# A change to a kernel

A Trainium2 kernel in raw Bass. Each change is traced through the code before it is run; then its result is given, and at the end why.

## The inputs

From the reference program:

~~~python
kernel_name = 'mk_vit_tower_postln_d1_tok_img1024_r4_4dbc27'
~~~

The reference program's inputs, by name, type and shape:

~~~text
x: float32 [8, 3, 256, 256]
L0_tok_scharr: float32 [2, 1, 3, 3]
L0_attn_Wq: float32 [256, 256]
L0_attn_bq: float32 [256]
L0_attn_Wk: float32 [256, 256]
L0_attn_bk: float32 [256]
L0_attn_Wv: float32 [256, 256]
L0_attn_bv: float32 [256]
L0_ffn_Wr: float32 [256, 8]
L0_ffn_W1: float32 [8, 256, 1024]
L0_ffn_W2: float32 [8, 1024, 256]
~~~

## The kernel

This version passes the check below. Parts that the changes do not touch are left out, as marked.

~~~python
from contextlib import ExitStack
import numpy as np
import concourse.bass as bass
from concourse import mybir
P = 128
ALU = mybir.AluOpType
ACT = mybir.ActivationFunctionType
AX_X = mybir.AxisListType.X
F32 = mybir.dt.float32
F32R = mybir.dt.float32r
BF16 = mybir.dt.bfloat16
U32 = mybir.dt.uint32
GRAY = (0.2989, 0.587, 0.114)
# ... lines 14 to 17 left out
def vit_tower_kernel(
# ... lines 19 to 22 left out
    bq: bass.AP,
    Wk: bass.AP,
    bk: bass.AP,
    Wv: bass.AP,
    bv: bass.AP,
    Wr: bass.AP,
# ... lines 29 to 31 left out
):
    B, CH, S, D = x.shape
    E, _, F = W1.shape
    DC, SC, FC = D // P, S // P, F // P
    T = B * S
    CAP = int(CAP_FACTOR * T / E)
    TAPS = 3
    REACH = P + 2
    SPAN = P + 4
    PAD_COLS = D + TAPS - 1
# ... lines 42 to 44 left out
    SCALE = float(D) ** -0.5
# ... lines 46 to 48 left out
    with ExitStack() as ctx:
        def sb(name, shape, dt=F32):
            return ctx.enter_context(nc.sbuf_tensor(name, shape, dt))
        def sem(name):
            return ctx.enter_context(nc.semaphore(name))
        bank = [ctx.enter_context(nc.psum_tensor(f"bank{i}", [P, 512], F32)) for i in range(8)]
        BIAS_OUT = 64
        ident = sb("ident", [P, P])
# ... lines 57 to 59 left out
        TAP_COLS = 2 * TAPS * TAPS
        taps = sb("taps", [1, TAP_COLS])
        one_row = sb("one_row", [1, P])
        half_taps = sb("half_taps", [P, TAP_COLS])
        rank = sb("rank", [P, SC, E])
        token_id = sb("token_id", [P, T // P], U32)
        minus_half = sb("minus_half", [P, 4])
# ... lines 67 to 76 stand in the diff
        key_bias = sb("key_bias", [P, DC])
        bias_dot = sb("bias_dot", [P, 1])
        VG, XG, VCOLS = D, D + E, D + 2 * E + 2
        side = sb("side", [P, DC, VCOLS - D])
        const_gate = sb("const_gate", [P, E])
        WCOLS = DC * F + FC * D
        PIECE = WCOLS // 4
# ... lines 84 to 96 left out
        wqk_hi, wqk_lo = halves(3 * DC * S, DC, D)
        wvT_hi, wvT_lo = halves(3 * DC * S + DC * D, DC, VCOLS)
        GRAY_AT = 3 * DC * S + DC * (D + VCOLS)
        gray_hi, gray_lo = [t[:, GRAY_AT:GRAY_AT + 2 * SC * PAD_COLS].rearrange("p (b s d) -> p b s d", b=2, s=SC)
                            for t in (attn_hi, attn_lo)]
        assert GRAY_AT + 2 * SC * PAD_COLS <= WCOLS
        BAND = TAPS * 2 * SPAN
        assert 2 * PIECE + BAND <= WCOLS
        band_hi, band_lo = [t[:, 0, 2 * PIECE:2 * PIECE + BAND].rearrange("p (t f n) -> p t f n", t=TAPS, f=2)
                            for t in (w_hi, w_lo)]
        PIX, MASK, EIN = 2 * CH * SC * D, TAPS * SPAN, E * NS * ROW
        assert PIX + 3 * MASK <= EIN
        images = sb("images", [P, EIN])
        tap_mask = images[:, PIX:PIX + MASK].rearrange("p (t n) -> p t n", t=TAPS)
        band = images[:, PIX + MASK:PIX + 3 * MASK].rearrange("p (t f n) -> p t f n", t=TAPS, f=2)
        pix = images[:, 0:PIX].rearrange("p (b c s d) -> p b c s d", b=2, c=CH, s=SC)
        red = sb("red", [P, 2, SC, D])
# ... lines 114 to 117 left out
        val = sb("val", [P, 2, SC, VCOLS - 2])
# ... lines 119 to 167 left out
        sums = sb("sums", [P, DC, CAP])
        slot_index = tokens_mem[:, 8 * D:8 * D + CAP]
        placed = sb("placed", [P, SC])
        def pick(b, s):
            return sums[:, s, :] if b == B - 1 else tokens_mem[:, s * CAP:(s + 1) * CAP]
        SUM_BANKS, TURNED, LAST_BANKS = (4, 5), ((2, 0), (2, D), (6, 0)), (3, 7, 4)
        y = tokens_mem[:, 0:2 * NS * D].rearrange("p (b j d) -> p b j d", b=2, j=NS)
        ystats = sb("ystats", [P, NS, 6])
        ymv = sb("ymv", [P, NS, 2])
        yve = sb("yve", [P, NS])
        ynmean = sb("ynmean", [P, NS])
        yrstd = sb("yrstd", [P, 2, NS])
        ynmr = sb("ynmr", [P, 2, NS])
        z = tokens_mem[:, 2 * NS * D:4 * NS * D].rearrange("p (b j d) -> p b j d", b=2, j=NS)
# ... lines 182 to 187 stand in the diff
        warm_ready = sem("warm_ready")
        wr_centred = sem("wr_centred")
        gate_in_ready = sem("gate_in_ready")
        tallied = sem("tallied")
        row_ready = sem("row_ready")
        taps_spread = sem("taps_spread")
        scaled_ready = sem("scaled_ready")
        part_ready = sem("part_ready")
        bias_in = sem("bias_in")
        consts_in = sem("consts_in")
        attn_w_in = sem("attn_w_in")
        wv_in = sem("wv_in")
# ... lines 200 to 208 left out
        pool_const = sem("pool_const")
        pool_step = sem("pool_step")
        dve_step = sem("dve_step")
        mask_ready = sem("mask_ready")
        band_ready = sem("band_ready")
        band_hi_ready = sem("band_hi_ready")
        band_lo_ready = sem("band_lo_ready")
        gray_hi_ready = sem("gray_hi_ready")
        gray_lo_ready = sem("gray_lo_ready")
        setup_mm = sem("setup_mm")
        setup_ev = sem("setup_ev")
        gray_ready = sem("gray_ready")
        conv_done = sem("conv_done")
        edges_ready = sem("edges_ready")
        xT_ready = sem("xT_ready")
# ... lines 224 to 235 left out
        wv_hi_ready = sem("wv_hi_ready")
        rowc_ready = sem("rowc_ready")
# ... lines 238 to 275 left out
        def _(sp):
            def load_picture(b):
                if b >= 2:
                    sp.wait_ge(gray_ready, b - 1)
                sp.dma_start(pix[:, b % 2].rearrange("p c s d -> p (c s) d"),
                             x[b].rearrange("c (s p) d -> p (c s) d", p=P)).then_inc(pix_in[b % 2], 16)
            def load_first(e):
                if e >= 2:
                    sp.wait_ge(w_lo_ready, 4 * (e - 1))
                sp.dma_start(w_raw[:, e % 2, 0:DC * F].rearrange("p (c f) -> p c f", c=DC),
                             W1[e].rearrange("(c p) f -> p c f", p=P)).then_inc(w_in[e % 2], 16)
            def load_second(e):
                sp.dma_start(w_raw[:, e % 2, DC * F:WCOLS].rearrange("p (c d) -> p c d", c=FC),
                             W2[e].rearrange("(c p) d -> p c d", p=P)).then_inc(w_in[e % 2], 16)
            def store_lone(b):
                sp.wait_ge(lone_ready, b + 1)
                sp.dma_start(out_rows[b * S:(b + 1) * S].rearrange("(s p) d -> p s d", p=P), lone[:, b % 2]
                             ).then_inc(lone_out[b % 2], 16)
            def load_rows(e):
                full = CAP // P
                sp.dma_start(ein[:, e, 0:full, :],
                             dispatched[e * CAP:e * CAP + full * P].rearrange("(j p) r -> p j r", p=P)
                             ).then_inc(ein_in[e], 16)
                sp.dma_start(ein[0:CAP - full * P, e, full, :],
                             dispatched[e * CAP + full * P:(e + 1) * CAP]).then_inc(ein_in[e], 16)
            def fill_table(k):
# ... lines 302 to 312 stand in the diff
                             ).then_inc(consts_in, 16)
            sp.dma_start(bvb[:, :], bv.rearrange("(o d) -> o d", o=1).broadcast_to([P, D])).then_inc(consts_in, 16)
            load_picture(2)
            load_picture(3)
            sp.wait_ge(pool_const, 2)
            for i in range(B + 2):
                if i < 2:
# ... lines 320 to 327 left out
                if i == L:
                    for b in range(L - 1 - TR, L - 1):
                        sp.wait_ge(rows_out[b % TR], 16 * SC * (b // TR + 1))
                    load_rows(0)
            for i in range(TR):
                sp.wait_ge(rows_out[i], 16 * SC * len(range(i, B, TR)))
            for e in (1, 0, *range(2, E)):
                if e == 0:
                    sp.wait_ge(early_turned, 1)
# ... lines 337 to 340 left out
            for i in range(2):
                sp.wait_ge(lone_out[i], 16 * (B // 2))
                sp.wait_ge(z_out[i], 16 * NS * (E // 2))
        @block.gpsimd
        def _(pool):
            steps = [0]
            def step(ins):
                steps[0] += 1
                ins.then_inc(pool_step, 1)
            def settle():
                pool.wait_ge(pool_step, steps[0])
            def link(ins):
                step(ins)
                settle()
            link(pool.memset(tap_mask[:, :, :], 0.0))
            for dy in range(TAPS):
                pool.affine_select(out=tap_mask[:, dy], in_=tap_mask[:, dy],
                                   compare_op=ALU.not_equal, fill=1.0, base=TAPS - dy,
                                   pattern=[[-1, SPAN]], channel_multiplier=1).then_inc(mask_ready, 1)
            for half in (gray_hi, gray_lo):
                step(pool.memset(half[:, :, :, 0:1].bitcast(F32), 0.0))
                step(pool.memset(half[:, :, :, PAD_COLS - 1:PAD_COLS].bitcast(F32), 0.0))
            settle()
            step(pool.memset(avg[:, :], 1.0 / D))
# ... lines 365 to 370 stand in the diff
            step(pool.memset(tri[:, :], 1.0))
            step(pool.memset(ones[:, :], 1.0))
            step(pool.memset(onehots[:, 0, :], 0.0))
            step(pool.memset(ymv[:, :, :], 1.0))
            settle()
            step(pool.affine_select(out=causal[:, S - P:S], in_=causal[:, S - P:S], compare_op=ALU.is_ge,
                                    fill=MASKED, base=0, pattern=[[-1, P]], channel_multiplier=1))
# ... lines 378 to 384 left out
            settle()
            pool.memset(minus_half[:, 0:4], -0.5).then_inc(pool_const, 1)
            def scale_rows(b):
# ... lines 388 to 391 left out
                link(pool.tensor_tensor(rstd[:, b % 2], ve[:, :], minus_half[:, 0:SC], ALU.pow))
                pool.tensor_tensor(nmr[:, b % 2], nmean[:, :], rstd[:, b % 2], ALU.mult).then_inc(rstd_ready, 1)
            def number_rows(b):
                if b >= TR:
                    pool.wait_ge(rows_out[b % TR], 16 * SC * (b // TR))
                step(pool.tensor_copy(trow[:, b % TR, :, D + 1:D + 2].bitcast(U32),
                                      token_id[:, SC * b:SC * b + SC].unsqueeze(2)))
            def scale_lone(b):
                link(pool.tensor_tensor(v2[:, :], rstd[:, b % 2], rstd[:, b % 2], ALU.mult))
                link(pool.tensor_tensor(v2n[:, :], v2[:, :], mv[:, :, 1], ALU.mult))
                link(pool.tensor_scalar(v2e[:, :], v2n[:, :], 1.0, EPS / 4, ALU.mult, ALU.add))
# ... lines 403 to 406 left out
            def gate_tokens(b):
                pool.wait_ge(rowc_ready, b + 1)
                if b >= 2:
                    pool.wait_ge(onehot_ready, b - 1)
                pool.tensor_tensor(gate_in[:, b % 2], val[:, b % 2, :, XG:XG + E],
                                   const_gate[:, :].unsqueeze(1).broadcast_to([P, SC, E]), ALU.add
                                   ).then_inc(gate_in_ready, 1)
            def tally(b):
# ... lines 415 to 417 left out
                link(pool.tensor_tensor(onehots[:, b + 1, :], onehots[:, b, :], onehot[:, b % 2, 0, :], ALU.add))
                pool.tensor_tensor(onehots[:, b + 1, :], onehots[:, b + 1, :], onehot[:, b % 2, 1, :], ALU.add
                                   ).then_inc(tallied, 1)
            def scatter(b):
                pool.wait_ge(slot_ready, b + 1)
                pool.wait_ge(factor_ready, b + 1)
                settle()
# ... lines 425 to 433 left out
            def add_blue(b):
                pool.wait_ge(blue_ready, b - 1)
                pool.wait_ge(warm_ready, b - 1)
                pool.tensor_tensor(red[:, b % 2], red[:, b % 2], pix[:, b % 2, 2], ALU.add).then_inc(gray_ready, 1)
# ... lines 438 to 455 left out
            def scale_out(e):
# ... lines 457 to 459 left out
                link(pool.tensor_tensor(yrstd[:, e % 2], yve[:, :], minus_half[:, 0:NS], ALU.pow))
                pool.tensor_tensor(ynmr[:, e % 2], ynmean[:, :], yrstd[:, e % 2], ALU.mult).then_inc(yrstd_ready, 1)
# ... lines 462 to 478 left out
            def scale_last(j):
                e, c = E - 1, slice(j, j + 1)
                pool.wait_ge(yvar_ready, E + j)
                link(pool.tensor_tensor(yrstd[:, e % 2, c], yve[:, c], minus_half[:, c], ALU.pow))
                pool.tensor_tensor(ynmr[:, e % 2, c], ynmean[:, c], yrstd[:, e % 2, c], ALU.mult
# ... lines 484 to 492 left out
        def _(act):
            def scale_blue(b):
                act.wait_ge(pix_in[b % 2], 16 * (b // 2 + 1))
                act.activation(pix[:, b % 2, 2], pix[:, b % 2, 2], ACT.Copy, scale=GRAY[2] / GRAY[0]
                               ).then_inc(blue_ready, 1)
            def gray_high(b):
                act.wait_ge(gray_ready, b + 1)
# ... lines 500 to 508 stand in the diff
                act.wait_ge(conv_done, DC * b + c + 1)
                act.activation(edges_abs[:, c].rearrange("p f s -> p (f s)"), bank[c][:, :], ACT.Abs
                               ).then_inc(edges_ready, 1)
            def tokens_high(b):
                act.wait_ge(xT_ready, b + 1)
                if b >= 2:
                    act.wait_ge(scores_done, b - 1)
                act.activation(xT_hi[:, b % 2], xT[:, b % 2], ACT.Copy).then_inc(xT_hi_ready, 1)
            def project_keys(b):
# ... lines 518 to 520 left out
                for c in range(DC):
                    ins = act.activation(yT_hi[:, c, :], bank[3][:, c * S:(c + 1) * S], ACT.Identity,
                                         bias=key_bias[:, c:c + 1])
                ins.then_inc(yT_hi_ready, 1)
            def project_values(b):
# ... lines 526 to 529 left out
                for s in range(SC):
                    act.activation(val[:, b % 2, s, :], bank[s][:, 0:VCOLS - 2], ACT.Copy)
            def row_constant(b):
                if b >= 1:
                    act.wait_ge(nbias_ready, SC * b)
                for s in range(SC):
                    ins = act.activation(rowc[:, s:s + 1], bank[s][:, VCOLS - 2:VCOLS - 1], ACT.Identity,
                                         bias=bias_dot[:, 0:1], scale=SCALE)
                ins.then_inc(rowc_ready, 1)
# ... lines 539 to 547 left out
            def prob_t(b):
# ... lines 549 to 551 left out
                act.activation(probT[:, :], bank[7][:, 0:S + P], ACT.Copy).then_inc(probT_ready, 1)
# ... lines 553 to 559 left out
            def norm_lone(b):
# ... lines 561 to 564 left out
                for s in range(SC):
                    ins = act.activation(lone[:, b % 2, s, :], trow[:, b % TR, s, 0:D], ACT.Copy,
# ... lines 567 to 574 left out
                                         accum_out=lsum[:, s:s + 1])
                ins.then_inc(lexp_ready, 1)
            def split_high(n):
                e, k = divmod(n, 4)
                c = slice(k * PIECE, (k + 1) * PIECE)
                act.wait_ge(w_in[e % 2], 32 * (e // 2 + 1))
                if e >= 2:
# ... lines 582 to 606 stand in the diff
                    gray_high(i + 1)
                project_keys(i)
                project_values(i)
                row_constant(i)
                if i + 2 < B:
                    scale_blue(i + 2)
                else:
# ... lines 614 to 618 left out
                if i < L:
                    edges(i + 1, 0)
                if i >= 1:
                    norm_rows(i - 1)
                if i < L:
                    edges(i + 1, 1)
                if i >= 1:
                    route_exp(i - 1)
                if i < L:
                    tokens_high(i + 1)
# ... lines 629 to 633 left out
            def ein_t(e):
                if e >= 2:
                    act.wait_ge(h_done, FC * (e - 1))
                for c, b in enumerate((3, 7) if e else (0, 1)):
                    act.wait_ge(einT_done, DC * e + c + 1)
                    act.activation(einT_hi[:, e % 2, c, :], bank[b][:, 0:CAP], ACT.Copy).then_inc(einT_hi_ready, 1)
# ... lines 640 to 645 left out
            def store_sums(e):
                if e >= 1:
                    act.wait_ge(turned, e)
                for c in range(DC):
# ... lines 650 to 653 left out
                    act.activation(sums[:, c, :], bank[SUM_BANKS[c]][:, 0:CAP], ACT.Copy).then_inc(sum_ready, 1)
            def norm_out(e):
# ... lines 656 to 658 left out
                for j, (_, n) in enumerate(SLOTS):
# ... lines 660 to 681 left out
            for j, (_, n) in enumerate(SLOTS):
# ... lines 683 to 687 left out
        def _(dve):
            steps = [0]
            def step(ins):
                steps[0] += 1
                ins.then_inc(dve_step, 1)
            def settle():
                dve.wait_ge(dve_step, steps[0])
            def link(ins):
                step(ins)
                settle()
            def make_gray(b):
                dve.wait_ge(pix_in[b % 2], 16 * (b // 2 + 1))
                link(dve.scalar_tensor_tensor(red[:, b % 2], pix[:, b % 2, 1], GRAY[1] / GRAY[0], pix[:, b % 2, 0],
                                              ALU.mult, ALU.add))
                dve.scalar_tensor_tensor(red[:, b % 2], pix[:, b % 2, 2], GRAY[2] / GRAY[0], red[:, b % 2],
                                         ALU.mult, ALU.add).then_inc(gray_ready, 1)
            def red_and_green(b):
                dve.wait_ge(pix_in[b % 2], 16 * (b // 2 + 1))
                dve.scalar_tensor_tensor(red[:, b % 2], pix[:, b % 2, 1], GRAY[1] / GRAY[0], pix[:, b % 2, 0],
                                         ALU.mult, ALU.add).then_inc(warm_ready, 1)
            def gray_low(b):
                dve.wait_ge(gray_hi_ready, b + 1)
                dve.tensor_tensor(gray_lo[:, b % 2, :, 1:D + 1], red[:, b % 2],
                                  gray_hi[:, b % 2, :, 1:D + 1].bitcast(F32), ALU.subtract).then_inc(gray_lo_ready, 1)
            def make_band(dx):
                dve.wait_ge(part_ready, dx + 1)
                for dy in range(1, TAPS):
                    for f in range(2):
# ... lines 716 to 722 stand in the diff
                    if dy < TAPS - 1:
                        settle()
            dve.memset(one_row[:, :], 1.0).then_inc(row_ready, 1)
            dve.memset(xT_hi[:, 0].bitcast(F32), 1.0).then_inc(still_ready, 1)
            dve.wait_ge(taps_spread, 1)
# ... lines 728 to 748 stand in the diff
                dve.wait_ge(edges_ready, DC * (b + 1))
                if b >= 2:
                    dve.wait_ge(scores_done, b - 1)
                dve.tensor_tensor(xT[:, b % 2], edges_abs[:, :, 0, :], edges_abs[:, :, 1, :], ALU.add
                                  ).then_inc(xT_ready, 1)
            def tokens_low(b):
                dve.wait_ge(xT_hi_ready, b + 1)
                dve.tensor_tensor(xT_lo[:, b % 2], xT[:, b % 2], xT_hi[:, b % 2].bitcast(F32), ALU.subtract
                                  ).then_inc(xT_lo_ready, 1)
            def split_low(n):
# ... lines 759 to 761 left out
                dve.tensor_tensor(w_lo[:, e % 2, c], w_raw[:, e % 2, c], w_hi[:, e % 2, c].bitcast(F32),
                                  ALU.subtract).then_inc(w_lo_ready, 1)
            def residual_in(b, s):
# ... lines 765 to 768 left out
                ins = dve.tensor_tensor(xb[:, b % 2, s, :], bank[2][:, s * D:(s + 1) * D], bvb[:, :], ALU.add)
                step(ins) if s < SC - 1 else ins.then_inc(xb_ready, 1)
            def keys_low(b):
                dve.wait_ge(yT_hi_ready, b + 1)
                for c in range(DC):
                    ins = dve.scalar_tensor_tensor(yT_lo[:, c, :], bank[3][:, c * S:(c + 1) * S],
                                                   key_bias[:, c:c + 1], yT_hi[:, c, :].bitcast(F32),
                                                   ALU.add, ALU.subtract)
# ... lines 777 to 779 left out
            def softmax_max(b):
# ... lines 781 to 783 left out
                for s in range(SC):
                    n = (s + 1) * P
                    dve.tensor_tensor_reduce(score[:, s, 0:n], bank[6][:, s * S:s * S + n],
                                             causal[:, S - n:S], -SCALE, -MASKED, ALU.add, ALU.min,
                                             nmax[:, s:s + 1]).then_inc(nmax_ready, 1)
                dve.wait_ge(rowc_ready, b + 1)
                for s in range(SC):
                    dve.wait_ge(nmax_ready, SC * b + s + 1)
                    dve.tensor_scalar(nbias[:, s:s + 1], nmax[:, s:s + 1], rowc[:, s:s + 1], rowc[:, s:s + 1],
                                      ALU.subtract, ALU.add).then_inc(nbias_ready, 1)
# ... lines 794 to 796 left out
            def residual(b):
                dve.wait_ge(attn_done, b + 1)
                settle()
# ... lines 800 to 802 left out
                for s, at in enumerate((7, 5)):
                    dve.scalar_tensor_tensor(resid[:, b % 2, s, :], bank[at][:, 0:D],
                                             rinv[:, b % 2, s:s + 1], xb[:, b % 2, s, :], ALU.mult, ALU.add
                                             ).then_inc(resid_ready, 1)
            def moments(b):
# ... lines 808 to 812 left out
                settle()
                for s in range(SC):
                    step(dve.bn_aggr(mv[:, s, :], stats[:, s, :]))
                settle()
                step(dve.tensor_scalar(nmean[:, :], mv[:, :, 0], -1.0, None, ALU.mult))
                dve.tensor_scalar(ve[:, :], mv[:, :, 1], EPS, None, ALU.add).then_inc(var_ready, 1)
            def route(b):
                dve.wait_ge(attn_done, b + 1)
                dve.wait_ge(gate_in_ready, b + 1)
                settle()
                for s, at in enumerate((7, 5)):
                    step(dve.scalar_tensor_tensor(gate[:, s, :], bank[at][:, VG:VG + E], rinv[:, b % 2, s:s + 1],
                                                  gate_in[:, b % 2, s, :], ALU.mult, ALU.add))
                settle()
                link(dve.tensor_reduce(lmax[:, :], gate[:, :, :], AX_X, ALU.max))
                peak = lmax[:, :].unsqueeze(2).broadcast_to([P, SC, E])
# ... lines 829 to 831 left out
                dve.tensor_tensor(lsub[:, :, :], gate[:, :, :], peak, ALU.subtract).then_inc(lsub_ready, 1)
                settle()
                link(dve.tensor_tensor(hrank[:, :, :], hit[:, :, :], rank[:, :, :], ALU.mult))
                if b >= 2:
                    dve.wait_ge(tallied, b - 1)
                link(dve.tensor_reduce(best[:, b % 2], hrank[:, :, :], AX_X, ALU.max))
                dve.tensor_tensor(onehot[:, b % 2], rank[:, :, :],
                                  best[:, b % 2].unsqueeze(2).broadcast_to([P, SC, E]), ALU.is_equal
# ... lines 840 to 843 left out
            def assign(b):
# ... lines 845 to 847 left out
                step(dve.tensor_tensor(mine[:, :, :], onehot[:, b % 2], count, ALU.mult))
                step(dve.tensor_scalar(base[:, :], best[:, b % 2], -float(CAP), float(E * CAP - 1),
                                       ALU.mult, ALU.add))
                settle()
                link(dve.tensor_reduce(place[:, :], mine[:, :, :], AX_X, ALU.add))
                step(dve.tensor_scalar(over[:, :], place[:, :], float(CAP), float(NOWHERE), ALU.is_gt, ALU.mult))
                step(dve.tensor_tensor(basep[:, :], base[:, :], place[:, :], ALU.add))
                settle()
                if b >= TR:
                    dve.wait_ge(rows_out[b % TR], 16 * SC * (b // TR))
                if b >= L - 1:
                    link(dve.tensor_tensor(placed[:, :], basep[:, :], over[:, :], ALU.add))
                    for s in range(SC):
# ... lines 861 to 889 stand in the diff
            settle()
# ... lines 891 to 896 stand in the diff
                    route(i - 1)
                if 1 <= i < L:
                    gray_low(i + 1)
                if i >= 2:
                    factor(i - 2)
                keys_low(i)
                if i >= 1:
# ... lines 904 to 916 left out
                if i < L:
                    tokens(i + 1)
                    tokens_low(i + 1)
# ... lines 920 to 926 left out
            def ein_t(e):
                for c, b in enumerate((3, 7) if e else (0, 1)):
                    dve.wait_ge(einT_hi_ready, DC * e + c + 1)
                    ins = dve.tensor_tensor(einT_lo[:, e % 2, c, :], bank[b][:, 0:CAP],
                                            einT_hi[:, e % 2, c, :].bitcast(F32), ALU.subtract)
                    ins.then_inc(einT_ready, 1)
            def hidden(e, j):
# ... lines 934 to 936 left out
                dve.scalar_tensor_tensor(lo, bank[n % 2][:, 0:CAP], 0.0, hi.bitcast(F32), ALU.max, ALU.subtract
                                         ).then_inc(h_ready, 1)
            def expert_out(e):
# ... lines 940 to 944 left out
                for j, (_, n) in enumerate(SLOTS):
                    at, o = TURNED[j]
                    dve.scalar_tensor_tensor(y[0:n, e % 2, j, :], bank[at][0:n, o:o + D],
                                             ein[0:n, e, j, D:D + 1], ein[0:n, e, j, 0:D],
                                             ALU.mult, ALU.add).then_inc(y_ready, 1)
            def expert_stats(e):
                for j, (_, n) in enumerate(SLOTS):
                    dve.wait_ge(y_ready, NS * e + j + 1)
                    step(dve.bn_stats(ystats[0:n, j, :], y[0:n, e % 2, j, :]))
            def expert_var(e):
                if e >= 1:
                    dve.wait_ge(yrstd_ready, e)
                settle()
                for j, (_, n) in enumerate(SLOTS):
                    step(dve.bn_aggr(ymv[0:n, j, :], ystats[0:n, j, :]))
                settle()
                step(dve.tensor_scalar(ynmean[:, :], ymv[:, :, 0], -1.0, None, ALU.mult))
                settle()
                dve.tensor_scalar(yve[:, :], ymv[:, :, 1], EPS, None, ALU.add).then_inc(yvar_ready, 1)
# ... lines 964 to 983 left out
            for j, (_, n) in enumerate(SLOTS):
                dve.wait_ge(last_done, j + 1)
                dve.scalar_tensor_tensor(y[0:n, e % 2, j, :], bank[LAST_BANKS[j]][0:n, 0:D],
                                         ein[0:n, e, j, D:D + 1], ein[0:n, e, j, 0:D],
                                         ALU.mult, ALU.add).then_inc(y_ready, 1)
                dve.wait_ge(y_ready, NS * e + j + 1)
                link(dve.bn_stats(ystats[0:n, j, :], y[0:n, e % 2, j, :]))
                link(dve.bn_aggr(ymv[0:n, j, :], ystats[0:n, j, :]))
                step(dve.tensor_scalar(ynmean[:, j:j + 1], ymv[:, j, 0:1], -1.0, None, ALU.mult))
                dve.tensor_scalar(yve[:, j:j + 1], ymv[:, j, 1:2], EPS, None, ALU.add).then_inc(yvar_ready, 1)
                settle()
        @block.tensor
        def _(pe):
            def product(to, a, b, first, last):
                (ah, al), (bh, bl) = a, b
                pe.matmul(to, ah, bh, start=first, stop=False)
                pe.matmul(to, ah, bl, start=False, stop=False)
# ... lines 1001 to 1038 stand in the diff
                for c in range(DC):
                    o = BIAS_OUT + c * E
                    for k in range(DC):
                        pe.matmul(bank[5][:, o:o + E], wv[:, k, c * P:(c + 1) * P], side[:, k, E:2 * E],
                                  start=(k == 0), stop=(k == DC - 1))
                o = BIAS_OUT + DC * E
                for k in range(DC):
                    ins = pe.matmul(bank[5][:, o:o + E], bvc[:, k:k + 1].broadcast_to([P, P]), side[:, k, E:2 * E],
# ... lines 1047 to 1066 stand in the diff
                                            of_band[:, dx, :, 2 - 2 * s:2 - 2 * s + REACH],
                                            start=first, stop=last, skip_group_check=True)
                if 2 in terms:
                    ins.then_inc(conv_done, 1)
            def project_keys(b):
                pe.wait_ge(xT_hi_ready, b + 1)
                if b >= 1:
                    pe.wait_ge(yT_ready, b)
                for t, (half, of_x) in enumerate(((wqk_hi, xT_hi), (wqk_lo, xT_hi), (wqk_hi, xT_lo))):
# ... lines 1076 to 1083 left out
            def tokens_as_rows(b):
# ... lines 1085 to 1087 left out
                for s in range(SC):
                    for c in range(DC):
                        ins = pe.transpose(bank[2][:, s * D + c * P:s * D + (c + 1) * P],
                                           xT[:, b % 2, c, s * P:(s + 1) * P], ident[:, :])
                ins.then_inc(xnat_done, 1)
            def project_values(b):
                if b == 0:
                    pe.wait_ge(setup_ev, 2)
                pe.wait_ge(edges_ready, DC * (b + 1))
                for s in range(SC):
                    t = slice(s * P, (s + 1) * P)
                    for k in range(DC):
                        ins = product(bank[s][:, 0:VCOLS], (xT_hi[:, b % 2, k, t], xT_lo[:, b % 2, k, t]),
                                      (wvT_hi[:, k, :], wvT_lo[:, k, :]), k == 0, k == DC - 1)
                ins.then_inc(v_done, 1)
            def scores(b):
# ... lines 1104 to 1106 left out
                for t, (half, of_x) in enumerate(((yT_hi, xT_hi), (yT_hi, xT_lo), (yT_lo, xT_hi))):
# ... lines 1108 to 1116 left out
            def prob_t(b):
# ... lines 1118 to 1121 left out
                pe.transpose(bank[7][:, 0:P], prob[:, 0, 0:P], ident[:, :])
                pe.transpose(bank[7][:, P:2 * P], prob[:, 1, 0:P], ident[:, :])
                pe.transpose(bank[7][:, 2 * P:3 * P], prob[:, 1, P:2 * P], ident[:, :]).then_inc(pT_done, 1)
# ... lines 1125 to 1140 left out
                pe.matmul(acc[:, o + E:o + 2 * E], tri[:, :], onehot[:, b % 2, 1, :], start=False, stop=True
                          ).then_inc(count_done, 1)
            def keep_warm(n):
                for _ in range(n):
                    pe.matmul(bank[3][:, :], xT_hi[:, 0, 0, 0:P], xT_hi[:, 0].rearrange("p c s -> p (c s)"),
                              start=True, stop=True)
            pe.wait_ge(row_ready, 1)
# ... lines 1148 to 1162 stand in the diff
                scores(i)
                if i >= 1:
                    count(i - 1)
                if i < L:
                    convolve(i + 1, 0)
                    convolve(i + 1, 1, (0, 1))
                    prob_t(i)
                    convolve(i + 1, 1, (2,))
                    attend(i)
                    tokens_as_rows(i + 1)
            keep_warm(5)
            prob_t(L)
            attend(L)
            def place(b):
                if b == L - 1:
                    pe.wait_ge(rowc_ready, B)
# ... lines 1179 to 1187 left out
            def early_turn():
                pe.wait_ge(ein_in[0], 32)
                for c in range(DC):
                    for j, (o, n) in enumerate(SLOTS):
                        ins = pe.matmul(bank[c][:, o:o + n], ein[0:n, 0, j, c * P:(c + 1) * P], ident[0:n, 0:n],
# ... lines 1193 to 1198 left out
            def ein_t(e):
                pe.wait_ge(ein_in[e], 32)
                pe.wait_ge(einT_ready, DC * e)
                for c, b in enumerate((3, 7)):
                    for j, (o, n) in enumerate(SLOTS):
                        ins = pe.transpose(bank[b][:, o:o + n], ein[0:n, e, j, c * P:(c + 1) * P],
                                           ident[0:n, 0:n])
# ... lines 1206 to 1225 left out
            def halves_of_second(e, first, end):
                return w_hi[:, e % 2, first:end], w_lo[:, e % 2, first:end]
# ... lines 1228 to 1239 left out
            def turn_out(e):
# ... lines 1241 to 1243 left out
                for i, (o, m) in enumerate(SLOTS):
                    to, at = TURNED[i]
                    for c in range(DC):
                        ins = pe.transpose(bank[to][0:m, at + c * P:at + (c + 1) * P], sums[:, c, o:o + m],
                                           ident[:, :])
# ... lines 1249 to 1279 left out
def kernel(**inputs):
# ... lines 1281 to 1290 left out
    for i, (shape, dtype) in enumerate(_OUTS):
# ... lines 1292 to 1297 left out
~~~

## The check

Each version is built for the chip and then run in the instruction-level simulator with its race detector on. The run must end, and the outputs must be finite and agree with the reference within bounds. A version can fail by a data race, a semaphore race, a deadlock, NaN or inf, wrong values, a read of memory that it has not written, or a refusal by the build. The simulator fills memory that was never written with NaN and refuses most reads of bytes that still belong to an earlier tile.

## Change 1, to the kernel above

~~~diff
--- before.py
+++ after.py
@@ -67,10 +67,9 @@
         blank = sb("blank", [P, ROW])
         avg = sb("avg", [P, P])
         wq = sb("wq", [P, DC, D])
-        wk = sb("wk", [P, DC, D])
+        wk = sb("wk", [P, DC, D + 1])
         wv = sb("wv", [P, DC, D])
         bqc = sb("bqc", [P, DC])
-        bkc = sb("bkc", [P, DC])
         bvc = sb("bvc", [P, DC])
         bvb = sb("bvb", [P, D])
         wr = sb("wr", [P, DC, E])
@@ -182,6 +181,11 @@
         taps_in = sem("taps_in")
         wr_in = sem("wr_in")
         mean_done = sem("mean_done")
+        wqk_ready = sem("wqk_ready")
+        first_gray_ready = sem("first_gray_ready")
+        gray_top_ready = sem("gray_top_ready")
+        key_bias_in = sem("key_bias_in")
+        band_end_ready = sem("band_end_ready")
         pick_ready = sem("pick_ready")
         early_turned = sem("early_turned")
         blue_ready = sem("blue_ready")
@@ -302,11 +306,11 @@
                 sp.dma_start(dispatched_w[:, k * KB:(k + 1) * KB, :],
                              blank[:, :].unsqueeze(1).broadcast_to([P, KB, ROW])).then_inc(blanked, 16)
             sp.dma_start(wq[:, :, :], Wq.rearrange("(p c) d -> p c d", c=DC)).then_inc(attn_w_in, 16)
-            sp.dma_start(wk[:, :, :], Wk.rearrange("(p c) d -> p c d", c=DC)).then_inc(attn_w_in, 16)
+            sp.dma_start(wk[:, :, 0:D], Wk.rearrange("(p c) d -> p c d", c=DC)).then_inc(attn_w_in, 16)
             sp.dma_start(pix[:, 0, :, 0, :], x[0, :, 0:P, :].rearrange("c p d -> p c d")).then_inc(first_pix, 16)
             sp.dma_start(pix[:, 0, :, 1, :], x[0, :, P:S, :].rearrange("c p d -> p c d")).then_inc(pix_in[0], 16)
+            sp.dma_start(wr[:, :, :], Wr.rearrange("(c p) e -> p c e", p=P)).then_inc(wr_in, 16)
             sp.dma_start(wv[:, :, :], Wv.rearrange("(c p) d -> p c d", p=P)).then_inc(wv_in, 16)
-            sp.dma_start(wr[:, :, :], Wr.rearrange("(c p) e -> p c e", p=P)).then_inc(wr_in, 16)
             load_picture(1)
             for c in range(DC):
                 sp.dma_start(bvc[:, c:c + 1], bv[c * P:(c + 1) * P].rearrange("(p o) -> p o", o=1)
@@ -365,6 +369,17 @@
             link(pool.memset(ident[:, :], 0.0))
             pool.affine_select(out=ident[:, :], in_=ident[:, :], compare_op=ALU.not_equal, fill=1.0,
                                base=0, pattern=[[-1, P]], channel_multiplier=1).then_inc(pool_const, 1)
+            pool.wait_ge(scaled_ready, 1)
+            pool.wait_ge(mask_ready, TAPS)
+            dx = TAPS - 1
+            parts = [band[:, dx]] + [sums[:, n, 0:2 * SPAN].rearrange("p (f n) -> p f n", f=2) for n in range(2)]
+            for dy in range(TAPS):
+                step(pool.tensor_tensor(parts[dy], tap_mask[:, dy].unsqueeze(1).broadcast_to([P, 2, SPAN]),
+                                        half_taps[:, dy * TAPS + dx:TAP_COLS:TAPS * TAPS].unsqueeze(2)
+                                        .broadcast_to([P, 2, SPAN]), ALU.mult))
+            settle()
+            link(pool.tensor_tensor(parts[0], parts[0], parts[1], ALU.add))
+            pool.tensor_tensor(parts[0], parts[0], parts[2], ALU.add).then_inc(band_end_ready, 1)
             link(pool.memset(blank[:, :], 0.0))
             pool.memset(blank[:, D + 1:D + 2].bitcast(U32), NOWHERE).then_inc(pool_const, 1)
             step(pool.memset(causal[:, :], 0.0))
@@ -500,9 +515,8 @@
                 if b >= 2:
                     act.wait_ge(conv_done, DC * (b - 1))
                 act.activation(gray_hi[:, b % 2, :, 1:D + 1], red[:, b % 2], ACT.Copy).then_inc(gray_hi_ready, 1)
-            def band_high():
-                act.wait_ge(band_ready, 2)
-                act.activation(band_hi[:, :, :, :], band[:, :, :, :], ACT.Copy).then_inc(band_hi_ready, 1)
+            def band_high(first, end):
+                act.activation(band_hi[:, first:end], band[:, first:end], ACT.Copy).then_inc(band_hi_ready, 1)
             def edges(b, c):
                 if b >= 1:
                     act.wait_ge(xT_ready, b)
@@ -582,25 +596,32 @@
                     act.wait_ge(h_used, FC * (e - 1))
                 act.activation(w_hi[:, e % 2, c], w_raw[:, e % 2, c], ACT.Copy).then_inc(w_hi_ready, 1)
             act.dma_start(taps[:, :], bass.AP(scharr.tensor, 0, [[0, 1], [1, TAP_COLS]])).then_inc(taps_in, 16)
-            act.dma_start(bqc[:, :], bq.rearrange("(p c) -> p c", c=DC)).then_inc(bias_in, 16)
-            act.dma_start(bkc[:, :], bk.rearrange("(p c) -> p c", c=DC)).then_inc(bias_in, 16)
+            act.dma_start(wk[:, :, D:D + 1], bk.rearrange("(p c o) -> p c o", c=DC, o=1),
+                          allow_slow_non_contiguous=True).then_inc(key_bias_in, 16)
             act.wait_ge(scaled_ready, 1)
             act.wait_ge(mask_ready, 1)
-            for dx in range(TAPS):
+            for dx in range(TAPS - 1):
                 for f in range(2):
                     tap = f * TAPS * TAPS + dx
                     ins = act.activation(band[:, dx, f, :], tap_mask[:, 0], ACT.Copy, scale=half_taps[:, tap:tap + 1])
                 ins.then_inc(part_ready, 1)
-            band_high()
-            gray_high(0)
-            act.wait_ge(setup_mm, 3)
+            act.dma_start(bqc[:, :], bq.rearrange("(p c) -> p c", c=DC)).then_inc(bias_in, 16)
+            act.wait_ge(band_ready, 2)
+            band_high(0, TAPS - 1)
+            act.wait_ge(gray_top_ready, 1)
+            act.activation(gray_hi[:, 0, 0, 1:D + 1], red[:, 0, 0], ACT.Copy).then_inc(first_gray_ready, 1)
+            act.wait_ge(band_end_ready, 1)
+            band_high(TAPS - 1, TAPS)
+            act.wait_ge(gray_ready, 1)
+            act.activation(gray_hi[:, 0, 1, 1:D + 1], red[:, 0, 1], ACT.Copy).then_inc(gray_hi_ready, 1)
+            for c in range(DC):
+                edges(0, c)
+            act.wait_ge(setup_mm, 2)
             for c in range(DC):
                 ins = act.activation(wvT_hi[:, c, 0:D], bank[2][:, c * D:(c + 1) * D], ACT.Copy)
             ins.then_inc(wv_hi_ready, 1)
-            for c in range(DC):
-                edges(0, c)
+            tokens_high(0)
             gray_high(1)
-            tokens_high(0)
             act.wait_ge(setup_ev, 1)
             for i in range(B):
                 if 1 <= i < L:
@@ -716,7 +737,7 @@
                         tap = (f * TAPS + dy) * TAPS + dx
                         ins = dve.scalar_tensor_tensor(band[:, dx, f, :], tap_mask[:, dy], half_taps[:, tap:tap + 1],
                                                        band[:, dx, f, :], ALU.mult, ALU.add)
-                        if dx < TAPS - 1 or dy < TAPS - 1:
+                        if dx < TAPS - 2 or dy < TAPS - 1:
                             step(ins)
                         else:
                             ins.then_inc(band_ready, 1)
@@ -728,21 +749,21 @@
             dve.tensor_scalar(half_taps[:, :], bank[4][:, 0:TAP_COLS], 0.5 * GRAY[0], None, ALU.mult).then_inc(scaled_ready, 1)
             dve.wait_ge(mask_ready, TAPS)
             dve.wait_ge(scaled_ready, 1)
-            for dx in range(TAPS):
+            for dx in range(TAPS - 1):
                 make_band(dx)
-            dve.wait_ge(pool_const, 1)
             dve.wait_ge(first_pix, 16)
             link(dve.scalar_tensor_tensor(red[:, 0, 0], pix[:, 0, 1, 0], GRAY[1] / GRAY[0], pix[:, 0, 0, 0],
                                           ALU.mult, ALU.add))
-            step(dve.scalar_tensor_tensor(red[:, 0, 0], pix[:, 0, 2, 0], GRAY[2] / GRAY[0], red[:, 0, 0],
-                                          ALU.mult, ALU.add))
+            dve.scalar_tensor_tensor(red[:, 0, 0], pix[:, 0, 2, 0], GRAY[2] / GRAY[0], red[:, 0, 0],
+                                     ALU.mult, ALU.add).then_inc(gray_top_ready, 1)
             dve.wait_ge(pix_in[0], 16)
             link(dve.scalar_tensor_tensor(red[:, 0, 1], pix[:, 0, 1, 1], GRAY[1] / GRAY[0], pix[:, 0, 0, 1],
                                           ALU.mult, ALU.add))
             dve.scalar_tensor_tensor(red[:, 0, 1], pix[:, 0, 2, 1], GRAY[2] / GRAY[0], red[:, 0, 1],
                                      ALU.mult, ALU.add).then_inc(gray_ready, 1)
+            dve.wait_ge(first_gray_ready, 1)
             gray_low(0)
-            dve.wait_ge(band_hi_ready, 1)
+            dve.wait_ge(band_hi_ready, 2)
             dve.tensor_tensor(band_lo[:, :, :, :], band[:, :, :, :], band_hi[:, :, :, :].bitcast(F32), ALU.subtract
                               ).then_inc(band_lo_ready, 1)
             def tokens(b):
@@ -861,29 +882,31 @@
                         dve.tensor_scalar(pick(b, s), slot_index, placed[:, s:s + 1], None, ALU.is_equal
                                           ).then_inc(pick_ready, 1)
                 dve.tensor_tensor(slot[:, b % TR, :], basep[:, :], over[:, :], ALU.add).then_inc(slot_ready, 1)
-            dve.wait_ge(setup_mm, 2)
-            biases = bank[4][:, DC:2 * DC].unsqueeze(2).broadcast_to([P, DC, 2])
-            step(dve.tensor_copy(side[:, :, 2 * E:VCOLS - D], biases))
-            step(dve.tensor_copy(key_bias[:, :], bank[4][:, 0:DC]))
-            step(dve.tensor_scalar(bias_dot[:, :], bank[4][:, 2 * DC:2 * DC + 1], SCALE, None, ALU.mult))
-            link(dve.tensor_copy(wqk_hi.rearrange("p a b -> p (a b)"), bank[3][:, :]))
-            dve.tensor_tensor(wqk_lo.rearrange("p a b -> p (a b)"), bank[3][:, :],
-                              wqk_hi.bitcast(F32).rearrange("p a b -> p (a b)"), ALU.subtract
-                              ).then_inc(setup_ev, 1)
+            dve.wait_ge(setup_mm, 1)
+            key_banks = bank[3], bank[6]
+            for c in range(DC):
+                step(dve.tensor_copy(wqk_hi[:, c, :], key_banks[c][:, 0:D]))
+            for c in range(DC):
+                step(dve.tensor_copy(side[:, c, 2 * E:VCOLS - D], key_banks[c][:, D:D + 1].broadcast_to([P, 2])))
+            settle()
+            for c in range(DC):
+                dve.tensor_tensor(wqk_lo[:, c, :], key_banks[c][:, 0:D], wqk_hi[:, c, :].bitcast(F32), ALU.subtract
+                                  ).then_inc(wqk_ready, 1)
             dve.wait_ge(mean_done, 1)
             dve.wait_ge(wr_in, 16)
             dve.tensor_tensor(side[:, :, E:2 * E], wr[:, :, :],
                               bank[5][:, 0:E].unsqueeze(1).broadcast_to([P, DC, E]), ALU.subtract
                               ).then_inc(wr_centred, 1)
+            tokens(0)
             dve.wait_ge(wv_hi_ready, 1)
             for c in range(DC):
                 step(dve.tensor_tensor(wvT_lo[:, c, 0:D], bank[2][:, c * D:(c + 1) * D],
                                        wvT_hi[:, c, 0:D].bitcast(F32), ALU.subtract))
+            tokens_low(0)
             make_gray(1)
-            tokens(0)
-            gray_low(1)
-            tokens_low(0)
             dve.wait_ge(setup_mm, 4)
+            step(dve.tensor_copy(key_bias[:, :], bank[4][:, 0:DC]))
+            dve.tensor_scalar(bias_dot[:, :], bank[4][:, 2 * DC:2 * DC + 1], SCALE, None, ALU.mult).then_inc(setup_ev, 1)
             step(dve.tensor_copy(side[:, :, 0:E], bank[5][:, BIAS_OUT:BIAS_OUT + DC * E].rearrange("p (c e) -> p c e", e=E)))
             step(dve.tensor_copy(const_gate[:, :], bank[5][:, BIAS_OUT + DC * E:BIAS_OUT + DC * E + E]))
             dve.wait_ge(wr_centred, 1)
@@ -891,6 +914,7 @@
             link(dve.tensor_copy(wvT_hi[:, :, D:VCOLS], side[:, :, :]))
             dve.tensor_tensor(wvT_lo[:, :, D:VCOLS], side[:, :, :], wvT_hi[:, :, D:VCOLS].bitcast(F32),
                               ALU.subtract).then_inc(setup_ev, 1)
+            gray_low(1)
             dve.wait_ge(pool_const, 3)
             for i in range(B):
                 if i >= 1:
@@ -1001,38 +1025,35 @@
                 return pe.matmul(to, al, bh, start=False, stop=last)
             def setup_keys():
                 pe.wait_ge(attn_w_in, 16 * 2)
-                for c in range(DC):
+                pe.wait_ge(key_bias_in, 16)
+                for c, to in enumerate((bank[3], bank[6])):
                     for k in range(DC):
-                        ins = pe.matmul(bank[3][:, c * D:(c + 1) * D], wq[:, k, c * P:(c + 1) * P],
+                        ins = pe.matmul(to[:, 0:D + 1], wq[:, k, c * P:(c + 1) * P],
                                         wk[:, k, :], start=(k == 0), stop=(k == DC - 1))
                 ins.then_inc(setup_mm, 1)
             def setup_biases():
-                pe.wait_ge(bias_in, 16 * 2)
-                pe.wait_ge(scaled_ready, 1)
+                pe.wait_ge(bias_in, 16)
                 for c in range(DC):
                     for k in range(DC):
                         pe.matmul(bank[4][:, c:c + 1], wk[:, k, c * P:(c + 1) * P], bqc[:, k:k + 1],
                                   start=(k == 0), stop=(k == DC - 1))
-                for c in range(DC):
-                    for k in range(DC):
-                        pe.matmul(bank[4][:, DC + c:DC + c + 1], wq[:, k, c * P:(c + 1) * P], bkc[:, k:k + 1],
-                                  start=(k == 0), stop=(k == DC - 1))
                 for k in range(DC):
                     ins = pe.matmul(bank[4][:, 2 * DC:2 * DC + 1], bqc[:, k:k + 1].broadcast_to([P, P]),
-                                    bkc[:, k:k + 1], start=(k == 0), stop=(k == DC - 1))
+                                    wk[:, k, D:D + 1], start=(k == 0), stop=(k == DC - 1))
                 ins.then_inc(setup_mm, 1)
+            def setup_mean():
+                pe.wait_ge(pool_const, 1)
+                pe.wait_ge(wr_in, 16)
+                for k in range(DC):
+                    ins = pe.matmul(bank[5][:, 0:E], avg[:, :], wr[:, k, :], start=(k == 0), stop=(k == DC - 1))
+                ins.then_inc(mean_done, 1)
             def setup_values():
-                pe.wait_ge(pool_const, 1)
                 pe.wait_ge(wv_in, 16)
                 for c in range(DC):
                     for k in range(DC):
                         ins = pe.transpose(bank[2][:, c * D + k * P:c * D + (k + 1) * P],
                                            wv[:, k, c * P:(c + 1) * P], ident[:, :])
                 ins.then_inc(setup_mm, 1)
-                pe.wait_ge(wr_in, 16)
-                for k in range(DC):
-                    ins = pe.matmul(bank[5][:, 0:E], avg[:, :], wr[:, k, :], start=(k == 0), stop=(k == DC - 1))
-                ins.then_inc(mean_done, 1)
             def setup_gate():
                 pe.wait_ge(wr_centred, 1)
                 pe.wait_ge(consts_in, 48)
@@ -1047,20 +1068,23 @@
                                     start=(k == 0), stop=(k == DC - 1))
                 ins.then_inc(setup_mm, 1)
             def convolve(b, c, terms=range(3)):
-                if 0 in terms:
+                if 0 in terms and b >= 1:
                     pe.wait_ge(gray_hi_ready, b + 1)
-                    if b >= 1:
-                        pe.wait_ge(rowc_ready, b)
+                    pe.wait_ge(rowc_ready, b)
                 acc = bank[c][:, :].rearrange("p (f s) -> p f s", f=2)
                 halves = (gray_hi, band_hi), (gray_lo, band_hi), (gray_hi, band_lo)
                 for t in terms:
                     half, of_band = halves[t]
                     if c == 0 and t == 1:
                         pe.wait_ge(gray_lo_ready, b + 1)
-                    for dx in range(TAPS):
-                        if b == 0 and c == 0 and dx == 0 and t != 1:
-                            pe.wait_ge(band_hi_ready if t == 0 else band_lo_ready, 1)
-                        for s in range(SC):
+                    if b == c == 0 and t == 2:
+                        pe.wait_ge(band_lo_ready, 1)
+                    for s in range(SC):
+                        if b == c == t == 0:
+                            pe.wait_ge(gray_hi_ready if s else first_gray_ready, 1)
+                        for dx in range(TAPS):
+                            if b == c == t == s == 0 and dx != 1:
+                                pe.wait_ge(band_hi_ready, 1 + dx // 2)
                             first, last = t == dx == s == 0, t == dx == TAPS - 1 and s == SC - 1
                             ins = pe.matmul(acc[:, :, s * (S - REACH):s * (S - REACH) + REACH],
                                             half[:, b % 2, s, c * P + dx:c * P + dx + P],
@@ -1148,15 +1172,21 @@
             pe.wait_ge(taps_in, 16)
             pe.matmul(bank[4][:, 0:TAP_COLS], one_row[:, :], taps[:, :], start=True, stop=True).then_inc(taps_spread, 1)
             pe.wait_ge(still_ready, 1)
-            keep_warm(10)
+            keep_warm(5)
             setup_keys()
+            pe.wait_ge(pool_const, 1)
+            convolve(0, 0, (0,))
+            convolve(0, 1, (0,))
+            setup_mean()
+            convolve(0, 0, (1,))
+            convolve(0, 1, (1,))
+            for c in range(DC):
+                convolve(0, c, (2,))
+            setup_values()
+            setup_gate()
             setup_biases()
-            setup_values()
-            for c in range(DC):
-                convolve(0, c)
-            setup_gate()
-            pe.wait_ge(setup_ev, 1)
             tokens_as_rows(0)
+            pe.wait_ge(wqk_ready, DC)
             for i in range(B):
                 project_keys(i)
                 project_values(i)
~~~

### Trace

1. Diff in order.
- wk widens to D+1 columns and bkc goes. Five semaphores are added.
- SP: wk lands in 0:D and the wr load moves ahead of wv.
- Pool: it builds band[:, 2], with sums as scratch, and increments band_end_ready.
- ACT: band_high is split, bk goes into wk's column D, bqc loads later, gray_high(0) is done in two halves, edges(0, c) moves before the wvT_hi copy, and tokens_high(0) before gray_high(1).
- DVE: make_band runs for two dx, gray_top_ready is added, key halves come from banks 3 and 6, tokens(0) moves before wvT_lo, key_bias/bias_dot and gray_low(1) move later.
- PE: setup_keys uses banks 3 and 6, setup_mean is split out, convolve puts s outside dx, the setup order changes, and the setup_ev wait becomes wqk_ready after tokens_as_rows(0).

2. Does column D of wk hold bk in the right layout? wq and wk use "(p c) d" and bk uses "(p c o) -> p c o", so partition p, chunk c is element 2p+c in each. The matmul `to[:, 0:D + 1]` covers 257 fp32 columns, 1028 bytes, within a bank. Column D is then Wq^T bk, the value the removed loop made. PE waits attn_w_in 32 and key_bias_in 16, both full counts. The two DMAs write disjoint bytes. wk grows 8 bytes per partition and bkc gave 8 back. Whether the builder knows `allow_slow_non_contiguous` is not shown by printed lines.

3. Pool band, dx=2. For dy=0,1,2 the half_taps slices start at 2, 5, 8 with step 9 below 18, giving {2,11}, {5,14}, {8,17}. That equals f*9+dy*3+dx. All operands are SBUF. Products use step, then settle, then a linked add, then the add carrying band_end_ready. Scratch needs 2*132 = 264 columns of sums. NS is three by TURNED, so CAP lies between 257 and 384, and its exact value is not printed. The later pick writes into sums are ordered through band_end_ready, ACT and band_hi_ready. Pool's wait for scaled_ready depends only on the taps DMA, one_row, the PE spread and DVE, none of which waits for later Pool work.

4. Band counts. part_ready reaches 2 and make_band asks for 1, then 2. In make_band(1), dy=2, both f give band_ready, total 2. The settle after dy=1 there also covers band 0's last steps. ACT band_high(0,2) gives band_hi_ready 1; band_high(2,3) after band_end_ready gives 2. PE asks for 1 at dx=0 and 2 at dx=2 (`1 + dx // 2`). DVE asks for 2 before reading all of band. The counts agree.

5. First picture. DVE top half gives gray_top_ready, ACT then first_gray_ready; the bottom half gives gray_ready 1, ACT then gray_hi_ready 1. PE waits first_gray_ready at s=0 and gray_hi_ready at s=1. gray_low(0) waits first_gray_ready and gray_hi_ready. The padding columns are settled before avg, hence before pool_const 1, which PE awaits before convolve. The start flag falls at t=dx=s=0, the first matmul issued in each of banks 0 and 1; stop falls at t=dx=2, s=1, the last. The start matmul clears the bank's bits once, as the Trainium skill's "PSUM — Partial Sum Buffer" describes, so the reordered adds still sum correctly.

6. setup_mm order: keys 1, values 2, gate 3, biases 4. DVE waits 1 for banks 3/6, ACT waits 2 for bank 2, DVE waits 4 for banks 4/5. Bank 4's earlier reader is half_taps; its removed scaled_ready wait in setup_biases is covered through ACT's band_hi_ready. Bank 5's mean is read before wr_centred, and setup_gate waits that.

7. Is there a cycle? ACT tokens_high(0) needs xT_ready 1 from DVE tokens(0), which needs edges_ready 2 from ACT earlier. DVE tokens_low(0) needs tokens_high(0), and only afterwards make_gray(1) lets ACT gray_high(1) go. Then DVE waits setup_mm 4, which PE reaches with wr_centred, consts_in 48 and bias_in 16. No cycle appears.

8. key_bias is a step just before bias_dot's setup_ev 1. VectorE's queue is strict FIFO, and ACT reads key_bias after setup_ev 1. DVE's own later read comes after the linked wvT_hi copy. wqk_ready reaches 2 and PE waits 2, so project_keys may rewrite bank 3 and scores bank 6.

9. Who protects bank 2? setup_values transposes wv into bank[2][:, 0:512], setup_mm 2. Its readers are ACT `wvT_hi[:, c, 0:D], bank[2]...` and DVE `wvT_lo[:, c, 0:D], bank[2]...`. The next writer is tokens_as_rows(0), `pe.transpose(bank[2][:, s * D + c * P:...` over the same 512 columns. Before the change, DVE ran both wvT_lo subtractions (which had waited wv_hi_ready) and then tokens(0), so xT_ready 1 followed both readers.

10. After the change ACT runs edges(0,0) and edges(0,1), then waits setup_mm 2, then copies bank 2. DVE runs tokens(0), giving xT_ready 1, and only then waits wv_hi_ready and reads bank 2. So xT_ready 1 can stand before either read begins. PE between setup_values and tokens_as_rows(0) waits wr_centred 1 (DVE, before tokens(0)), consts_in 48 and bias_in 16. None follows a bank 2 read. setup_ev 2, which does follow them, is waited only in project_values(0), later; wqk_ready comes after the transposes and concerns banks 3/6 anyway.

11. Could the three hidden lines at the head of tokens_as_rows close it? They are left out. The transposes read xT, whose semaphore is xT_ready; waiting that, plus a conditional wait for the previous picture, would leave the gap open. A hidden wait on xT_lo_ready would close it, since tokens_low(0) follows wvT_lo. No printed line gives such a wait. The skill's PSUM page also says two engines in one bank and quadrant at once collide, so even timing overlap would matter.

12. Weighing. Counts, shapes and convolution order hold. The weak spot is bank 2: moving tokens(0) ahead of wvT_lo, and edges(0) ahead of wvT_hi, removes the transitive order between those reads and tokens_as_rows(0). The forecast is a race report on bank 2 between a PE transpose and the ACT or DVE read. What remains uncertain is the unseen waits in tokens_as_rows.

Verdict before the run: it fails with a data race (chance of passing: 32 in 100).

### Result

The version failed with a data race.

~~~text
PsumBankConflict: PSUM bank conflict (core 0): PE WRITE(bank2) and the earlier Activation READ(bank2) both use PSUM bank 2, partitions 0-31, and nothing orders them: the earlier instruction is Activation instruction #15 and engine PE is only synchronized with Activation instructions through #13.
Prior Instruction I-618 : ACT Activation out=[dt.float32r@w_hi_set+6418:[[8192, 128], [1, 256]]] in=[dt.float32@bank2_set+256:[[512, 128], [1, 256]], 0, 1, 0] func=ActivationFunctionType.Copy  update:S[wv_hi_ready]++1
Current Instruction I-2486 :  PE Matmult wait:S[xT_ready]>=1 out=[dt.float32@bank2_set:[[512, 128], [1, 128]]] in=[dt.float32@ident_set:[[128, 128], [1, 128]], dt.float32@xT_set:[[1024, 128], [1, 128]]] start_tensor_calc=True stop_tensor_calc=True is_transpose=True tile_size=(128, 128) tile_position=(0, 0) 
~~~

## Trying a fix

Steps 9 and 10 found this. The message's Activation #15 is the second `wvT_hi` copy out of bank 2, and the PE transpose in `tokens_as_rows(0)` waits for `xT_ready` 1, which reaches only Activation #13. The wait must also cover DVE's `wvT_lo` reads; `xT_lo_ready` 1 follows both.

~~~diff
--- before.py
+++ after.py
@@ -1186,4 +1186,5 @@
             setup_gate()
             setup_biases()
+            pe.wait_ge(xT_lo_ready, 1)
             tokens_as_rows(0)
             pe.wait_ge(wqk_ready, DC)
~~~

`tokens_low(0)` stands behind both `wvT_lo` subtractions on DVE, and those waited for `wv_hi_ready`, so PE is ordered after all reads of bank 2. No cycle arises: DVE reaches `tokens_low(0)` before its wait for `setup_mm` 4, and the ACT copies need only `setup_mm` 2. The second `xT_lo_ready` increment comes later on the same engine. The main risk is another fault that this early stop hid, in left-out lines. Chance of passing: 86 in 100.

The patched version passed the check.

The run confirms that PE's wait for `xT_lo_ready` 1 removes the conflict and that no fault hidden behind it shows in the simulator; the patched version was not run on a chip. It cures the fault. It gives up the overlap of the first transposes with `tokens_high(0)` and `tokens_low(0)`, slightly more order than the bank needs. A wait for `setup_ev` 1 at that place also follows both reads, but was not tried.

## Why change 1 failed

The rule, from the message and the Trainium skill's "PSUM — Partial Sum Buffer" page, is that accesses by two engines to one bank and quadrant must be ordered.

Before the change DVE waited for `wv_hi_ready`, issued both `wvT_lo` subtractions and only then ran `tokens(0)`, so `xT_ready` 1 stood behind every read of the bank.

A chip is exposed too: the page says overlap raises `PSUM_COLLISION` and corrupts reads, and an early transpose overwrites unread weights.

The trace in hindsight. Step 10 decided it, and step 9 correctly named the old protection. Step 11 rested on the left-out head of `tokens_as_rows`; the failing run shows that no hidden wait closed the gap to the ACT read, and the patched version supplies the `xT_lo_ready` wait that the step named as sufficient. The message names only the ACT read; by the printed order DVE's read was left open as well. Step 2's doubt about `allow_slow_non_contiguous` is settled, since the version reached the simulator. Step 3 left CAP unprinted, so its 264 scratch columns were not checked against it; the patched version keeps that code and passes.

To carry over. When setup work is reordered to signal a later stage sooner, list each PSUM bank the old order protected indirectly and check that the next writer's semaphore still follows every reader of it, on ACT as well as DVE.
